# A change to a kernel

A Trainium2 kernel in raw Bass. Each change is traced through the code before it is run; then its result is given, and at the end why.

## The inputs

From the reference program:

~~~python
kernel_name = 'mk_decoder_preln_d4_seqx_r8_8d0b15'
~~~

The reference program's inputs, by name, type and shape:

~~~text
x: float32 [4, 256, 256]
ctx_1024: float32 [4, 256, 128]
fside_BxSx2_0: float32 [4, 256, 2]
L0_attn_W_qkv: float32 [768, 256]
L0_attn_W_out: float32 [256, 256]
L0_xattn_in_proj_w: float32 [256, 128]
L0_xattn_conv_w: float32 [256, 4]
L0_xattn_conv_b: float32 [256]
L0_xattn_x_proj_w: float32 [40, 256]
L0_xattn_dt_proj_w: float32 [256, 8]
L0_xattn_dt_proj_b: float32 [256]
L0_xattn_A_log: float32 [256, 16]
L0_xattn_D: float32 [256]
L0_ffn_gate_w: float32 [16, 256]
L0_ffn_w_gate: float32 [16, 176, 256]
L0_ffn_w_up: float32 [16, 176, 256]
L0_ffn_w_down: float32 [16, 256, 176]
L1_attn_wq: float32 [256, 256]
L1_attn_wk: float32 [256, 256]
L1_attn_wv: float32 [256, 256]
L1_attn_wo: float32 [256, 256]
L1_xattn_in_proj_w: float32 [256, 128]
L1_xattn_conv_w: float32 [256, 1, 4]
L1_xattn_conv_b: float32 [256]
L1_xattn_x_proj_w: float32 [40, 256]
L1_xattn_dt_proj_w: float32 [256, 8]
L1_xattn_dt_proj_b: float32 [256]
L1_xattn_A_log: float32 [256, 16]
L1_xattn_D: float32 [256]
L1_ffn_gate_w: float32 [1024, 256]
L1_ffn_up_w: float32 [1024, 256]
L1_ffn_down_w: float32 [256, 1024]
L2_attn_Wq: float32 [256, 256]
L2_attn_bq: float32 [256]
L2_attn_Wk: float32 [128, 256]
L2_attn_bk: float32 [128]
L2_attn_Wv: float32 [128, 256]
L2_attn_bv: float32 [128]
L2_attn_Wo: float32 [256, 256]
L2_attn_bo: float32 [256]
L2_attn_rand_matrix: float32 [8, 16]
L2_xattn_Wq: float32 [128, 128]
L2_xattn_bq: float32 [128]
L2_xattn_Wk: float32 [128, 128]
L2_xattn_bk: float32 [128]
L2_ffn_gate_w: float32 [8, 256]
L2_ffn_w_gate: float32 [8, 256, 176]
L2_ffn_w_up: float32 [8, 256, 176]
L2_ffn_w_down: float32 [8, 176, 256]
L2_ffn_sw_gate: float32 [256, 704]
L2_ffn_sw_up: float32 [256, 704]
L2_ffn_sw_down: float32 [704, 256]
L2_ffn_shared_gate_w: float32 [256, 1]
L3_attn_W_in: float32 [256, 256]
L3_attn_b_in: float32 [256]
L3_attn_W_decay: float32 [256, 256]
L3_attn_b_decay: float32 [256]
L3_attn_W_gate: float32 [256, 256]
L3_attn_b_gate: float32 [256]
L3_attn_W_out: float32 [256, 256]
L3_attn_b_out: float32 [256]
L3_attn_decay_bias: float32 [256]
L3_xattn_Wq: float32 [256, 256]
L3_xattn_Wkv: float32 [128, 512]
L3_xattn_Wout: float32 [256, 256]
L3_xattn_bout: float32 [256]
L3_ffn_gate_weight: float32 [64, 256]
L3_ffn_gate_up_proj: float32 [64, 192, 256]
L3_ffn_down_proj: float32 [64, 256, 96]
~~~

## The kernel

This version passes the check below. Parts that the changes do not touch are left out, as marked.

~~~python
from contextlib import ExitStack
import numpy as np
import concourse.bass as bass
from concourse import mybir
F32 = mybir.dt.float32
I32 = mybir.dt.int32
U32 = mybir.dt.uint32
BF16 = mybir.dt.bfloat16
F16 = mybir.dt.float16
ALU = mybir.AluOpType
ACT = mybir.ActivationFunctionType
AX_X = mybir.AxisListType.X
P = 128
B, S, D = 4, 256, 256
CTX = 128
T = B * S
TILES = T // P
KD = D // P
# ... lines 19 to 31 left out
        self.sem, self.made, self.turn = sem, 0, None
    def mark(self, ins):
        self.made += 1
        ins.then_inc(self.sem, 1)
    def wait(self, eng):
        eng.wait_ge(self.sem, self.made if self.turn is None else self.turn + self.made)
    def link(self, eng, ins):
        self.mark(ins)
        self.wait(eng)
class Machine:
    def __init__(self, nc, ctx, dram):
        self.nc, self.ctx, self.dram = nc, ctx, dram
# ... lines 44 to 46 left out
        self.hT = self.sb("hT", [P, KD, T])
# ... lines 48 to 51 left out
        self.psum = ctx.enter_context(nc.psum_tensor("psum", [P, 4 * PAIR], F32))
# ... lines 53 to 57 left out
        self.h_ready = self.sem("h_ready")
# ... lines 59 to 64 left out
    def sb(self, name, shape, dt=F32):
        return self.ctx.enter_context(self.nc.sbuf_tensor(name, shape, dt))
    def sem(self, name):
        if self.stage_sems is None:
            return self.ctx.enter_context(self.nc.semaphore(name))
        self.stage_sems += 1
        assert self.stage_sems <= STAGE_SEMS
        return self.ctx.enter_context(self.nc.semaphore(name, num=self.first_stage_sem + self.stage_sems - 1))
    def pair(self, i, rows=P):
# ... lines 74 to 90 left out
    def wait_weights(self, eng, group):
        eng.wait_ge(self.w_loaded[group][0], self.w_loaded[group][1])
# ... lines 93 to 98 left out
        ins = nc.vector.bn_aggr(m.moments[:, t, :], m.stats[:, t, :])
# ... lines 100 to 129 left out
        self.m, self.first = m, first
        self.names = [n for n, _ in jobs]
        self.takers = [k for _, k in jobs]
        self.filled = m.sem(label + "_filled")
# ... lines 134 to 136 left out
    def pair(self, name, rows=P):
# ... lines 138 to 147 left out
def project(m, pe, jobs, name, w, rhs, chunks, rows=P, turn=None):
# ... lines 149 to 184 left out
def linear_attention(m, n, j):
# ... lines 186 to 195 left out
    with nc.Block(name="l0_attn") as block:
        @block.sync
        def _(sp):
            m.load_weights(sp, [g for g in reversed(m.w_loaded) if g not in FIRST_WEIGHTS])
        @block.gpsimd
        def _(pool):
            norm_gpsimd(m, pool, n)
# ... lines 203 to 208 stand in the diff
                for i, x in enumerate("qkv"):
                    project(m, pe, jobs, x + str(c), wcols(w, KD * i + c), feature_rhs(m.hT), KD,
                            turn=j if c + i == 0 else None)
# ... lines 212 to 225 left out
        @block.vector
# ... lines 227 to 232 stand in the diff
                for i in range(2):
# ... lines 234 to 241 left out
                o.mark(nc.vector.tensor_tensor_scan(sums[0][:], m.w["carry"][:], r[1][:], 0.0, ALU.mult, ALU.add))
                o.mark(nc.vector.tensor_tensor_scan(sums[1][:], m.w["carry"][:], e[1][:], 0.0, ALU.mult, ALU.add))
# ... lines 244 to 251 left out
def state_space(m, layer, n):
# ... lines 253 to 265 left out
    gate = m.sb(g + "gate", [P, TILES, S])
# ... lines 267 to 270 left out
    SLOTS = 4
    bc = [m.sb(g + f"bc{i}", [P, 2, T]) for i in range(SLOTS)]
    scratch = nc.dram_tensor(g + "scratch", (X_DBL, T), F32).ap()
# ... lines 274 to 281 left out
    GROUPS = N_STATE // SLOTS
    with nc.Block(name=g + "block") as block:
        @block.sync
        def _(sp):
# ... lines 286 to 288 left out
            rows = scratch[DT_RANK:X_DBL, :].rearrange("(a n) t -> n a t", n=N_STATE)
# ... lines 290 to 370 left out
        def _(act):
# ... lines 372 to 399 left out
            with act.Fori(0, GROUPS) as i:
                for s in range(SLOTS):
                    for c in range(KD):
                        act.wait_ge(read_ready, i * (SLOTS * KD) + s * KD + c + 1)
                        at = i * SLOTS + s
# ... lines 405 to 456 left out
def softplus_tail(dve, ops, o, s, sq, p, relu, delta, delta_ready):
# ... lines 458 to 463 left out
    o.link(dve, times(p, 1.0, s, ALU.add, ALU.mult))
# ... lines 465 to 471 stand in the diff
    with eng.Fori(1, groups) as i:
        for s in range(GROUP):
# ... lines 474 to 480 stand in the diff
    K = top
    F = rows * chunks
    PAD = 8 - top
    BLOCKS = -(-((K * T + E * (P - 1)) // P) // GROUP) * GROUP
    GROUPS = BLOCKS // GROUP
    FEWEST = K * T // P // GROUP
    GONE = -2.0
# ... lines 488 to 504 stand in the diff
    turns = sb(tag + "turns", [P, GROUPS])
# ... lines 506 to 538 stand in the diff
    bank = lambda i: m.psum[:, i * 512:(i + 1) * 512]
# ... lines 540 to 546 stand in the diff
    in_ps = [bank(i)[:, 0:2 * F] for i in (2, 3)]
    gT_ps = [bank(i)[0:rows, 0:chunks * P].rearrange("p (c t) -> p c t", t=P) for i in (4, 5)]
# ... lines 549 to 560 stand in the diff
    UNITS = shared * TILES
    if shared:
        assert shared == GROUP
        s_in_ps = [bank(i)[:, 0:2 * F] for i in (0, 1)]
        s_gT_ps = bank(2)[0:rows, 0:chunks * P].rearrange("p (c t) -> p c t", t=P)
        s_y_ps = [bank(i)[:, 0:D] for i in (3, 7)]
        s_in, s_silu, s_gate, s_turned, s_gT, s_down, s_weighed, s_added = (
# ... lines 568 to 574 stand in the diff
            if t == 0:
                pe.wait_ge(in_loaded[e], 16)
# ... lines 577 to 583 stand in the diff
            v = u - 1
# ... lines 585 to 590 left out
        if u >= 2:
            t, e = divmod(u - 2, shared)
            pe.wait_ge(s_gT, u - 1)
            if t == 0:
                pe.wait_ge(down_loaded[e], 16)
# ... lines 596 to 602 stand in the diff
        act.wait_ge(shared_ready, 1)
        for u in range(UNITS + 3):
            if u < UNITS:
                act.wait_ge(s_in, u + 1)
# ... lines 607 to 634 left out
    def group_count(eng):
        eng.wait_ge(lists_ready, 2)
        return eng.value_load(more_turns[0:1, 0:1], min_val=0, max_val=GROUPS - FEWEST) + FEWEST
# ... lines 638 to 673 stand in the diff
            m.wait_weights(pool, "routing")
            if shared:
                shared_gpsimd(pool)
            groups = group_count(pool)
# ... lines 678 to 687 left out
            def gather(i, s, first):
                pool.wait_ge(token_ready, i * 2 + (1 + (s + 1) // 2 if s % 2 == 0 else (s + 1) // 2))
                pool.sem_inc(may_gather, 1)
                if not first:
# ... lines 692 to 698 stand in the diff
            for s in range(GROUP):
# ... lines 700 to 705 left out
            for c in range(K):
                if c < K - 1:
                    last = pool.value_load(last_block[0:1, c:c + 1], min_val=0, max_val=BLOCKS - 1)
# ... lines 709 to 719 left out
        def _(pe):
# ... lines 721 to 728 left out
            ins.then_inc(routed_ready, 1)
# ... lines 730 to 736 stand in the diff
                nc.tensor.matmul(counts, lhsT=m.w["ones"][:], rhs=before[:, TILES, :], start=True,
# ... lines 738 to 744 stand in the diff
                pe.wait_ge(tokens_ready, c + 1)
# ... lines 746 to 767 left out
                                       stop=True)
# ... lines 769 to 778 stand in the diff
                        ins = nc.tensor.transpose(xT_ps[s % 2][:, k, :], x[s % GROUP][:, k * P:(k + 1) * P], m.ident[:])
# ... lines 780 to 791 stand in the diff
                    d = s - 2
                    pe.wait_ge(gate_done, base + (d + 1))
                    if not first or d >= 2:
                        pe.wait_ge(gT_ready, base + (d - 1))
                    for c in range(chunks):
                        ins = nc.tensor.transpose(gT_ps[d % 2][:, c, :], gated[d % 2][:, c * rows:(c + 1) * rows],
                                                  m.ident[:])
# ... lines 799 to 816 stand in the diff
                gate = logits[:, :, routed:R].rearrange("p t o -> p (t o)")
                nc.scalar.activation(open_gate[:], gate, ACT.Sigmoid).then_inc(shared_ready, 1)
                shared_scalar(act)
# ... lines 820 to 826 stand in the diff
                    if not first or s >= 2:
                        act.wait_ge(in_done, base + (s - 1))
                    nc.scalar.activation(xT[s % 2][:], xT_ps[s % 2], ACT.Copy).then_inc(xT_ready, 1)
                if (not first or s >= 1) and (not last or s < 1):
                    d = s - 1
                    act.wait_ge(in_done, base + (d + 1))
                    if not first or d >= 2:
                        act.wait_ge(gate_done, base + (d - 1))
                    nc.scalar.activation(silu[d % 2][:], in_ps[d % 2][:, 0:F], ACT.Silu).then_inc(silu_done, 1)
                if not first:
# ... lines 837 to 862 stand in the diff
            o.mark(nc.vector.tensor_scalar(limits[:], iota[:, 0:TILES], float(P), None, ALU.mult))
# ... lines 864 to 869 stand in the diff
            dve.wait_ge(exps, 1)
# ... lines 871 to 883 left out
            for t in range(TILES):
                o.link(dve, nc.vector.tensor_tensor(before[:, t + 1, :], before[:, t, :], goes[:, t, :], ALU.add))
# ... lines 886 to 914 stand in the diff
            o.link(dve, nc.vector.tensor_scalar(block_of[:], block_of[:], ROUND, None, ALU.add))
            o.link(dve, nc.vector.tensor_scalar(block_of[:], block_of[:], ROUND, None, ALU.subtract))
            nc.vector.tensor_reduce(latest[:], block_of[:], AX_X, ALU.max).then_inc(latest_ready, 1)
            o.mark(nc.vector.tensor_copy(block16[:], block_of[:]))
            o.link(dve, nc.vector.scalar_tensor_tensor(out=lane16[:], in0=block_of[:], scalar=-float(P), in1=slot[:],
                                                       op0=ALU.mult, op1=ALU.add))
# ... lines 921 to 932 stand in the diff
            nc.vector.tensor_copy(token_of[:, 0:BLOCKS], table).then_inc(table_ready, 1)
            o.link(dve, nc.vector.tensor_copy(slot_index[:], slot[:]))
            dve.wait_ge(latest_turned, 1)
            nc.vector.tensor_reduce(last_block[:], latest_rows.rearrange("o (c p) -> o c p", p=P), AX_X, ALU.max).then_inc(
                last_ready, 1)
            groups = group_count(dve)
            dve.sem_inc(y_ready, 1)
            def step(base, s, first, last):
                if (not first or s >= 2) and (not last or s < 2):
                    d = s - 2
                    dve.wait_ge(g_turned, base + (d + 1))
                    if not first or d >= 2:
                        dve.wait_ge(down_done, base + (d - 1))
                    nc.vector.tensor_copy(gatedT[d % 2][:], gT_ps[d % 2]).then_inc(gT_ready, 1)
                if (not first or s >= 1) and (not last or s < 1):
                    d = s - 1
                    dve.wait_ge(silu_done, base + (d + 1))
                    if not first or d >= 2:
                        dve.wait_ge(g_turned, base + (d - 1))
                    nc.vector.tensor_tensor(gated[d % 2][:], silu[d % 2][:], in_ps[d % 2][:, F:2 * F],
                                            ALU.mult).then_inc(gate_done, 1)
                if not first or s >= 3:
                    d = s - 3
# ... lines 956 to 962 stand in the diff
                if floor is not None:
                    o.link(dve, nc.vector.tensor_scalar(row[:], row[:], floor, None, ALU.max))
# ... lines 965 to 971 stand in the diff
                if c:
                    dve.wait_ge(accumulated, (c - 1) * TILES + t + 1)
# ... lines 974 to 976 left out
def rotate(m, dve, jobs, name, swapped, cos, sin, tmp, out, bias=(None, None)):
    nc, o = m.nc, m.dve_order
    for x, table, t, b in ((name, cos, tmp[0], bias[0]), (swapped, sin, tmp[1], bias[1])):
        jobs.wait_filled(dve, x)
        src = jobs.pair(x).rearrange("p (b s) -> p b s", s=S)
# ... lines 982 to 988 left out
class Attention:
    LAG = 16
    BLOCK = 8
# ... lines 992 to 996 left out
    def __init__(self, m, tag, heads, causal):
# ... lines 998 to 1001 left out
        self.rows = len(self.Q_PARTS) * self.hd
# ... lines 1003 to 1009 left out
        sb, sem = m.sb, lambda s: m.sem(tag + s)
# ... lines 1011 to 1025 left out
        self.scratch = m.nc.dram_tensor(tag + "parts", (2, 3, KD, P, T), BF16).ap()
        self.ident = sb(tag + "ident", [P, P], BF16)
        if causal:
            self.after = sb(tag + "after", [P, P], BF16)
# ... lines 1030 to 1037 left out
        self.loaded = [sem(f"loaded{i}") for i in range(len(self.SPANS))]
        self.neg_loaded = m.neg_sems[tag]
        self.slots = [x for s in range(self.n + 40) for x in self.slots_of(s)]
    def slots_of(self, s):
        n, blocks = self.n, self.n // self.BLOCK
        found = []
# ... lines 1044 to 1055 left out
    def bank(self, i):
        return self.m.psum[:, i * 512:(i + 1) * 512]
# ... lines 1058 to 1081 left out
    def load(self, eng, i, c, x):
        base, tile = (64 * c, 0) if self.sides == 2 else (0, c * self.hpc)
        cols = slice(self.SPANS[i][0] * S, self.SPANS[i][1] * S)
        for r, part in enumerate((self.Q_PARTS, self.K_PARTS)[x]):
            rows = slice(base + r * self.hd, base + (r + 1) * self.hd)
            src = self.scratch[x, part, c].rearrange("(h f) t -> f h t", f=self.hd)
            eng.dma_start(self.packed["qk"[x]][rows, tile:tile + self.hpc, cols], src[:, :, cols]).then_inc(self.loaded[i], 16)
# ... lines 1089 to 1139 left out
        step = self.sides
# ... lines 1141 to 1229 left out
        last = n // self.BLOCK - 1
# ... lines 1231 to 1261 left out
        last = ("outT", B - 1)
# ... lines 1263 to 1311 left out
        tables = [w(x)[:].unsqueeze(1).to_broadcast([P, B, S]) for x in ("cos", "sin")]
# ... lines 1313 to 1315 left out
        tables = [t[:].rearrange("p (b s) -> p b s", s=S) for t in turns]
# ... lines 1317 to 1404 left out
            def turn(i):
                x = ("q", "k")[i % 2] + str(i // 2)
                rotate(m, dve, jobs, x, x + "s", tables[0], tables[1], tmp,
                       a.rotated[i % 2].rearrange("p (b s) -> p b s", s=S))
                dve.sem_inc(a.rot_ready, 1)
# ... lines 1410 to 1436 left out
    chunks = [("q", 0), ("q", 1), ("k", 0)]
# ... lines 1438 to 1449 left out
    weight = [m.pair(3)[:, 0:HPC * HPC].rearrange("p (k q) -> p k q", q=HPC), m.sb(tag + "weight1", [P, HPC, HPC])[:]]
# ... lines 1451 to 1727 left out
                o.link(dve, nc.vector.tensor_tensor(d, d, m.w["carry"][:], ALU.mult))
# ... lines 1729 to 1735 left out
    blocks = x.rearrange("p (b e) -> p b e", e=MX_BLOCK)
# ... lines 1737 to 1739 left out
    blocks = lambda a: a.rearrange("p (b e) -> p b e", e=MX_BLOCK)
    n = x.shape[-1] // MX_BLOCK
    spread = lambda a: a.unsqueeze(2).to_broadcast([P, n, MX_BLOCK])
    o.link(eng, nc.vector.tensor_reduce(scale, blocks(x), AX_X, ALU.max, apply_absolute_value=True))
# ... lines 1744 to 1749 left out
    ins = ops.tensor_tensor(x, x, work, ALU.subtract)
# ... lines 1751 to 1761 left out
    gateT, upT = (m.sb(tag + x + "T", [P, KD, INNER]) for x in ("gate", "up"))
# ... lines 1763 to 1767 left out
    silu = m.sb(tag + "silu", [P, INNER])
# ... lines 1769 to 1815 left out
            def turn(t):
                pe.wait_ge(inner_rounded, t + 1)
                if t:
                    pe.wait_ge(innerT_ready, t)
                for f in range(KI):
                    ins = nc.tensor.transpose(m.pair(2)[:, f * P:(f + 1) * P], inner[:, f * P:(f + 1) * P], m.ident[:])
                ins.then_inc(inner_turned, 1)
# ... lines 1823 to 1906 left out
def weights(m):
# ... lines 1908 to 1915 left out
    m.ident = m.w["ident"]
    m.ctxT = m.w["ctxT"]
# ... lines 1918 to 1925 stand in the diff
    "l0f_": [("l0f_router", [P, KD, 16])],
# ... lines 1927 to 1936 left out
             ("l3a_out_b", [P, D])],
# ... lines 1938 to 1954 stand in the diff
            @block.sync
            def _(sp):
                sp.dma_start(m.resid[:], dram["x"]).then_inc(loaded_x, 16)
# ... lines 1958 to 1961 left out
                nc.gpsimd.memset(m.minus_half[:], -0.5)
# ... lines 1963 to 1978 stand in the diff
# ... lines 1979 to 2003 left out
def constants():
    c = {}
    c["ident"] = np.eye(P, dtype=np.float32)
    carry = np.ones((P, T), np.float32)
    carry[:, ::S] = 0
    c["carry"] = carry
    c["iota"] = np.broadcast_to(np.arange(P, dtype=np.float32), (P, P)).copy()
# ... lines 2011 to 2016 stand in the diff
    inv = (np.float32(10000.0) ** (-(np.arange(0, 16, 2, dtype=np.float32) / np.float32(16)))).astype(np.float32)
# ... lines 2018 to 2026 left out
    axis, which = f % 8 // 4, f % 4 // 2
# ... lines 2028 to 2095 left out
    gate = np.concatenate([i["L2_ffn_w_gate"], cut(i["L2_ffn_sw_gate"])])
# ... lines 2097 to 2108 left out
    dram = {n: nc.dram_tensor("in_" + n, a.shape, mybir.dt.from_np(a.dtype), kind="ExternalInput").ap()
            for n, a in arrays.items()}
# ... lines 2111 to 2115 left out
~~~

## The check

Each version is built for the chip and then run in the instruction-level simulator with its race detector on. The run must end, and the outputs must be finite and agree with the reference within bounds. A version can fail by a data race, a semaphore race, a deadlock, NaN or inf, wrong values, a read of memory that it has not written, or a refusal by the build. The simulator fills memory that was never written with NaN and refuses most reads of bytes that still belong to an earlier tile.

## Change 1, to the kernel above

~~~diff
--- before.py
+++ after.py
@@ -203,6 +203,7 @@
         @block.tensor
         def _(pe):
             m.wait_weights(pe, "consts")
+            m.wait_weights(pe, "spans")
             norm_tensor(m, pe, n)
             m.wait_weights(pe, "l0_attn")
             for c in range(KD):
@@ -227,6 +228,7 @@
         def _(dve):
             o = m.dve_order
             norm_vector(m, dve, n)
+            m.wait_weights(dve, "spans")
             m.wait_weights(dve, "consts")
             for c in range(KD):
                 dve.wait_ge(jobs.emptied["scalar"], 2 * c + 2)
@@ -465,7 +467,9 @@
     times(p, 2.0, relu, ALU.mult, ALU.add, out=delta).then_inc(delta_ready, 1)
 ROUTED_BY = 9
 GROUP = 4
-BACKS = 3 * TILES
+BACKS_OF = {"l0f_": 3 * TILES, "l2f_": 2 * TILES, "l3f_": 2 * TILES}
+EXPERTS_PER_WORD = 64
+EVERY_EXPERT = sum(EXPERTS_PER_WORD ** k for k in range(GROUP))
 def by_steps(eng, groups, step, lag):
     for s in range(GROUP):
         step(0, s, True, False)
@@ -474,7 +478,7 @@
             step(i * GROUP, s, False, False)
     for s in range(lag):
         step(groups * GROUP, s, False, True)
-def experts(m, n, j, tag, routed, top, rows, chunks, ahead, shared=0, normalize=False, floor=None):
+def experts(m, n, j, tag, routed, top, rows, chunks, shared=0, normalize=False, floor=None):
     nc = m.nc
     E = routed
     R = routed + (1 if shared else 0)
@@ -488,17 +492,18 @@
     sb, sem = m.sb, lambda s: m.sem(tag + s)
     router, iota, token = m.w[tag + "router"], m.w["iota"], m.w["token"]
     ring = lambda name, shape, count, dt=F32: [sb(tag + f"{name}{i}", shape, dt) for i in range(count)]
-    combine = sb(tag + "combine", [P, TILES, E])
     probs = sb(tag + "probs", [P, TILES, routed + PAD])
-    rest = sb(tag + "rest", [P, TILES, routed + PAD])
+    combine = probs
+    spare = sb(tag + "spare", [P, (3 * TILES + 1) * (routed + PAD)]) if shared else m.hT[:].rearrange("p k t -> p (k t)")
+    W = routed + PAD
+    rest = spare[:, 0:TILES * W].rearrange("p (t e) -> p t e", e=W)
+    goes = spare[:, TILES * W:TILES * (W + E)].rearrange("p (t e) -> p t e", e=E)
+    before = spare[:, TILES * (W + E):TILES * (W + 2 * E) + E].rearrange("p (t e) -> p t e", e=E)
+    over = spare[:, TILES * (W + E):TILES * (W + 2 * E)].rearrange("p (e t) -> p e t", t=TILES)
+    slots = spare[:, TILES * (W + E):TILES * (W + 2 * E)].rearrange("p (t e) -> p t e", e=E)
     best = sb(tag + "best", [P, TILES, 8])
     row = sb(tag + "row", [P, TILES])
-    goes = sb(tag + "goes", [P, TILES, E])
-    before = sb(tag + "before", [P, TILES + 1, E])
     number = sb(tag + "number", [P, TILES, E])
-    slots = sb(tag + "slots", [P, TILES, E])
-    picked = [sb(tag + f"picked{i}", [P, TILES, E]) for i in range(2)]
-    over = sb(tag + "over", [P, E, TILES])
     blocks, ends, starts = (sb(tag + s, [P, E]) for s in ("blocks", "ends", "starts"))
     limits = sb(tag + "limits", [P, TILES])
     earlier = sb(tag + "earlier", [P, TILES])
@@ -506,33 +511,35 @@
     slot, weight, block_of = (sb(tag + s, [P, K, TILES]) for s in ("slot", "weight", "block_of"))
     slot_index = sb(tag + "slot_index", [P, K, TILES], U32)
     owner, groups_f = sb(tag + "owner", [P, 1]), sb(tag + "groups_f", [P, 1])
-    owners_diag = sb(tag + "owners_diag", [P, P])
-    owners = sb(tag + "owners", [1, P], I32)
+    words = sb(tag + "words", [1, 2, GROUPS + 1], I32)
     more_turns = sb(tag + "more_turns", [1, 1], I32)
     latest = sb(tag + "latest", [P, K])
     last_block = sb(tag + "last_block", [1, K], I32)
     counting = sb(tag + "counting", [P, P, TILES], F16)
     block16, lane16 = (sb(tag + s, [P, K, TILES], F16) for s in ("block16", "lane16"))
     number16 = sb(tag + "number16", [P, TILES], F16)
-    lane_hot = ring("lane_hot", [P, P, TILES], 2, F16)
-    block_hot = ring("block_hot", [P, BLOCKS, TILES], 2, F16)
+    tables = sb(tag + "tables", [P, max(2 * (P + BLOCKS) * TILES, 4 * GROUP * D)], F16)
+    lane_hot = [tables[:, i * P * TILES:(i + 1) * P * TILES].rearrange("p (l t) -> p l t", t=TILES) for i in range(2)]
+    block_hot = [tables[:, (2 * P + i * BLOCKS) * TILES:(2 * P + (i + 1) * BLOCKS) * TILES].rearrange("p (b t) -> p b t", t=TILES)
+                 for i in range(2)]
+    picked = [tables[:, i * P * TILES:i * P * TILES + 2 * TILES * E].bitcast(F32).rearrange("p (t e) -> p t e", e=E)
+              for i in range(2)]
     token_of = sb(tag + "token_of", [P, BLOCKS + 2], U32)
     token_now = ring("token_now", [P, 2], 2, U32)
     open_gate = sb(tag + "open_gate", [P, TILES]) if shared else None
     shared_y = ring("shared_y", [P, D], 2) if shared else None
     up = ring("up", [P, F], 2) if shared else None
-    x = ring("x", [P, D], GROUP)
+    x, y = ([tables[:, 2 * i * D:2 * (i + 1) * D].bitcast(F32) for i in range(k * GROUP, (k + 1) * GROUP)] for k in range(2))
     xT = ring("xT", [P, KD, P], 2)
-    w_in = sb(tag + "w_in", [P, ahead, KD, 2 * F])
-    w_down = sb(tag + "w_down", [rows, ahead, chunks, D])
-    place = lambda b: b & (ahead - 1)
-    shared_place = lambda e: ahead - shared + e
+    w_in = sb(tag + "w_in", [P, routed + shared, KD, 2 * F])
+    w_down = sb(tag + "w_down", [rows, routed + shared, chunks, D])
     silu = ring("silu", [P, F], 2)
     gated = ring("gated", [P, F], 2)
     gatedT = ring("gatedT", [rows, chunks, P], 2)
-    y = ring("y", [P, D], GROUP)
     hT_rows = m.hT[:].rearrange("p k (t d) -> p (k t) d", d=D)
-    back = [b[:] for b in ring("back", [P, D], TILES)] + [b[:, t, :] for b in (m.h, hT_rows) for t in range(TILES)]
+    BACKS = BACKS_OF[tag]
+    back = [b[:, t, :] for b in (m.h, hT_rows) for t in range(TILES)] + [
+        b[:] for b in ring("back", [P, D], BACKS - 2 * TILES)]
     h_rows = nc.dram_tensor(tag + "h_rows", (T, D), F32).ap()
     y_rows = nc.dram_tensor(tag + "y_rows", (BLOCKS * P, D), F32).ap()
     y_groups = y_rows.rearrange("(g b p) d -> g b p d", b=GROUP, p=P)
@@ -540,7 +547,7 @@
     logits = bank(4)[:, 0:TILES * R].rearrange("p (t e) -> p t e", e=R)
     rank = bank(5)[:, 0:TILES * E]
     counts = bank(6)[:, 0:E]
-    owner_row = bank(6)[:, 0:P]
+    owner_words = m.psum[0:1, 6 * 512:6 * 512 + 2 * (GROUPS + 1)].rearrange("o (i g) -> o i g", g=GROUPS + 1)
     table = bank(4)[:, 0:BLOCKS]
     latest_rows = m.psum[0:1, 5 * 512:5 * 512 + K * P]
     xT_ps = [bank(i)[:, 0:D].rearrange("p (k t) -> p k t", t=P) for i in (0, 1)]
@@ -549,12 +556,12 @@
     y_ps = [bank(i)[:, 0:D] for i in (6, 7)]
     (routed_ready, less_max, exps, shared_ready, goes_ready, counted, owner_ready, owners_filled, lists_ready,
      lanes_ready, tokens_ready, tabled, table_ready, h_stored, token_ready, x_turned, xT_ready,
-     in_done, silu_done, gate_done, g_turned, gT_ready, down_done, y_ready, filled, may_gather, may_load,
+     in_done, silu_done, gate_done, g_turned, gT_ready, down_done, y_ready, there, may_gather, there_for,
      accumulated, latest_ready, latest_turned, last_ready) = (
         sem(s) for s in ("logits", "less_max", "exps", "shared", "goes", "counted", "owner", "owners_filled",
                          "lists", "lanes", "tokens", "tabled", "table", "h_stored", "token", "x_turned",
-                         "xT", "in_done", "silu", "gate", "g_turned", "gT", "down_done", "y", "filled",
-                         "may_gather", "may_load", "accumulated", "latest", "latest_turned", "last"))
+                         "xT", "in_done", "silu", "gate", "g_turned", "gT", "down_done", "y", "there",
+                         "may_gather", "there_for", "accumulated", "latest", "latest_turned", "last"))
     in_loaded, down_loaded, y_stored = (
         [sem(f"{s}{i}") for i in range(GROUP)] for s in ("in_loaded", "down_loaded", "y_stored"))
     x_loaded, back_loaded = m.gather_sems[tag]
@@ -568,7 +575,7 @@
             sem(s) for s in ("s_in", "s_silu", "s_gate", "s_turned", "s_gT", "s_down", "s_weighed", "s_added"))
     EARLIER = 16 if shared else 0
     def source(name, e):
-        return m.dram[tag + name][bass.ds(e, 1)].rearrange("o p x -> (o p) x")
+        return m.dram[tag + name][e]
     def shared_tensor(pe, u):
         if u < UNITS:
             t, e = divmod(u, shared)
@@ -577,7 +584,7 @@
             if u >= 2:
                 pe.wait_ge(s_silu, u - 1)
             for k in range(KD):
-                ins = nc.tensor.matmul(s_in_ps[u % 2], lhsT=m.hT[:, k, t * P:(t + 1) * P], rhs=w_in[:, shared_place(e), k, :],
+                ins = nc.tensor.matmul(s_in_ps[u % 2], lhsT=m.hT[:, k, t * P:(t + 1) * P], rhs=w_in[:, routed + e, k, :],
                                        start=(k == 0), stop=(k == KD - 1))
             ins.then_inc(s_in, 1)
         if 1 <= u <= UNITS:
@@ -596,7 +603,7 @@
             if e == 0 and t >= 2:
                 pe.wait_ge(s_weighed, t - 1)
             for c in range(chunks):
-                ins = nc.tensor.matmul(s_y_ps[t % 2], lhsT=gatedT[u % 2][:, c, :], rhs=w_down[:, shared_place(e), c, :],
+                ins = nc.tensor.matmul(s_y_ps[t % 2], lhsT=gatedT[u % 2][:, c, :], rhs=w_down[:, routed + e, c, :],
                                        start=(e == 0 and c == 0), stop=(e == shared - 1 and c == chunks - 1))
             ins.then_inc(s_down, 1)
     def shared_scalar(act):
@@ -638,36 +645,25 @@
     with nc.Block(name=tag + "block") as block:
         @block.sync
         def _(sp):
+            def load(e, k):
+                sp.dma_start(w_in[:, e, :, :].rearrange("p c x -> p (c x)"), source("w_in", e)).then_inc(in_loaded[k], 16)
+                sp.dma_start(w_down[:, e, :, :].rearrange("p c x -> p (c x)"), source("w_down", e)).then_inc(down_loaded[k], 16)
+            def arrived(e):
+                done = e // GROUP * 16 + 16 + EARLIER
+                sp.wait_ge(in_loaded[e % GROUP], done)
+                sp.wait_ge(down_loaded[e % GROUP], done)
+                sp.sem_inc(there, 1)
             for e in range(shared):
-                at = shared_place(e)
-                sp.dma_start(w_in[:, at, :, :].rearrange("p c x -> p (c x)"), source("w_in", routed + e)).then_inc(in_loaded[e], 16)
-                sp.dma_start(w_down[:, at, :, :].rearrange("p c x -> p (c x)"), source("w_down", routed + e)).then_inc(
-                    down_loaded[e], 16)
-            sp.wait_ge(m.h_ready, TILES * (n + 1))
-            sp.dma_start(h_rows.rearrange("(t p) d -> p t d", p=P), m.h[:]).then_inc(h_stored, 16)
-            with sp.Fori(FEWEST, GROUPS) as i:
-                sp.dma_start(y_groups[bass.ds(i, 1)].rearrange("o b p d -> p (o b) d"),
-                             m.h[:, 0:GROUP, :]).then_inc(filled, 16)
-            groups = group_count(sp)
-            def step(base, s, first, last):
-                e = sp.value_load(owners[0:1, bass.ds(base + s, 1)], min_val=0, max_val=E - 1)
-                for w, name, used, loaded in ((w_in, "w_in", in_done, in_loaded), (w_down, "w_down", down_done, down_loaded)):
-                    if first and shared and base + s >= ahead - shared:
-                        sp.wait_ge(s_in if w is w_in else s_down, UNITS - shared + s + 1)
-                    if not first:
-                        sp.wait_ge(used, base + (s - ahead + 1))
-                        sp.sem_inc(may_load, 1)
-                    if not first or base or shared:
-                        sp.wait_ge(loaded[s], base * (16 // GROUP) + (16 if shared else 0))
-                    sp.sem_inc(may_load, 1)
-                    sp.dma_start(w[:, bass.ds(place(base + s), 1), :, :].rearrange("p o c x -> p (o c x)"), source(name, e)).then_inc(
-                        loaded[s], 16)
-            for g in range(ahead // GROUP):
-                for s in range(GROUP):
-                    step(g * GROUP, s, True, False)
-            with sp.Fori(ahead // GROUP, groups) as i:
-                for s in range(GROUP):
-                    step(i * GROUP, s, False, False)
+                load(routed + e, e)
+            for e in range(E):
+                if e >= GROUP:
+                    arrived(e - GROUP)
+                elif shared:
+                    sp.wait_ge(in_loaded[e], EARLIER)
+                    sp.wait_ge(down_loaded[e], EARLIER)
+                load(e, e % GROUP)
+            for e in range(E - GROUP, E):
+                arrived(e)
         @block.gpsimd
         def _(pool):
             norm_gpsimd(m, pool, n)
@@ -692,7 +688,7 @@
                     pool.wait_ge(x_turned, i * GROUP + (s - GROUP + 1))
                     pool.sem_inc(may_gather, 1)
                 nc.gpsimd.indirect_dma_start(
-                    x[s][:], None, h_rows, bass.IndirectOffsetOnAxis(ap=token_now[s // 2][:, s % 2:s % 2 + 1], axis=0)).then_inc(
+                    x[s], None, h_rows, bass.IndirectOffsetOnAxis(ap=token_now[s // 2][:, s % 2:s % 2 + 1], axis=0)).then_inc(
                         x_loaded[s], 16)
                 if s % 2:
                     next_tokens(i, s, first)
@@ -730,7 +726,7 @@
             m.wait_weights(pe, "routing")
             def count():
                 pe.wait_ge(goes_ready, 1)
-                nc.tensor.matmul(rank, lhsT=m.w["earlier"][:], rhs=goes[:].rearrange("p t e -> p (t e)"),
+                nc.tensor.matmul(rank, lhsT=m.w["earlier"][:], rhs=goes.rearrange("p t e -> p (t e)"),
                                  start=True, stop=False)
                 nc.tensor.matmul(rank, lhsT=m.w["ones"][:], rhs=before[:, 0:TILES, :].rearrange("p t e -> p (t e)"),
                                  start=False, stop=True)
@@ -738,7 +734,7 @@
                                  stop=True).then_inc(counted, 1)
             def list_owners():
                 pe.wait_ge(owner_ready, 1)
-                nc.tensor.matmul(owner_row, lhsT=m.w["ones"][:], rhs=owners_diag[:], start=True,
+                nc.tensor.matmul(owner_words, lhsT=owner[:], rhs=m.w["packing"][:, :, 0:GROUPS + 1], start=True,
                                  stop=True).then_inc(owners_filled, 1)
             def list_tokens(c):
                 pe.wait_ge(lanes_ready, c + 1)
@@ -769,10 +765,15 @@
             ins.then_inc(latest_turned, 1)
             groups = group_count(pe)
             pe.wait_ge(table_ready, 1)
-            def step(base, s, first, last):
-                turn = lambda d: base * (16 // GROUP) + ((s - d) // GROUP + 1) * 16 + (EARLIER if d else 0)
+            def experts_of(i):
+                found = []
+                for k in range(2):
+                    word = pe.value_load(words[0:1, k, bass.ds(i, 1)], min_val=0, max_val=(E - 1) * EVERY_EXPERT)
+                    found.append([(word >> 6 * s) & (E - 1) for s in range(GROUP)])
+                return found
+            def step(base, s, first, last, owners):
                 if not last:
-                    pe.wait_ge(x_loaded[s % GROUP], turn(0))
+                    pe.wait_ge(x_loaded[s % GROUP], base * (16 // GROUP) + (s // GROUP + 1) * 16)
                     if not first or s >= 2:
                         pe.wait_ge(xT_ready, base + (s - 1))
                     for k in range(KD):
@@ -780,12 +781,14 @@
                     ins.then_inc(x_turned, 1)
                 if (not first or s >= 1) and (not last or s < 1):
                     d = s - 1
+                    e = owners[0][s]
+                    pe.wait_ge(there, e + 1)
+                    pe.sem_inc(there_for, 1)
                     pe.wait_ge(xT_ready, base + (d + 1))
-                    pe.wait_ge(in_loaded[d % GROUP], turn(1))
                     if not first or d >= 2:
                         pe.wait_ge(gate_done, base + (d - 1))
                     for k in range(KD):
-                        ins = nc.tensor.matmul(in_ps[d % 2], lhsT=xT[d % 2][:, k, :], rhs=w_in[:, bass.ds(place(base + d), 1), k, :].rearrange("p o x -> p (o x)"),
+                        ins = nc.tensor.matmul(in_ps[d % 2], lhsT=xT[d % 2][:, k, :], rhs=w_in[:, bass.ds(e, 1), k, :].rearrange("p o x -> p (o x)"),
                                                start=(k == 0), stop=(k == KD - 1))
                     ins.then_inc(in_done, 1)
                 if (not first or s >= 2) and (not last or s < 2):
@@ -799,18 +802,29 @@
                     ins.then_inc(g_turned, 1)
                 if not first or s >= 3:
                     d = s - 3
+                    e = owners[1][s]
                     pe.wait_ge(gT_ready, base + (d + 1))
-                    pe.wait_ge(down_loaded[d % GROUP], turn(3))
                     if not first or d >= 2:
                         pe.wait_ge(y_ready, base + d)
                     for c in range(chunks):
-                        ins = nc.tensor.matmul(y_ps[d % 2], lhsT=gatedT[d % 2][:, c, :], rhs=w_down[:, bass.ds(place(base + d), 1), c, :].rearrange("p o x -> p (o x)"),
+                        ins = nc.tensor.matmul(y_ps[d % 2], lhsT=gatedT[d % 2][:, c, :], rhs=w_down[:, bass.ds(e, 1), c, :].rearrange("p o x -> p (o x)"),
                                                start=(c == 0), stop=(c == chunks - 1))
                     ins.then_inc(down_done, 1)
-            by_steps(pe, groups, step, 3)
+            owners = experts_of(0)
+            for s in range(GROUP):
+                step(0, s, True, False, owners)
+            with pe.Fori(1, groups) as i:
+                owners = experts_of(i)
+                for s in range(GROUP):
+                    step(i * GROUP, s, False, False, owners)
+            owners = experts_of(groups)
+            for s in range(3):
+                step(groups * GROUP, s, False, True, owners)
         @block.scalar
         def _(act):
             norm_scalar(m, act, j)
+            act.wait_ge(m.h_ready, TILES * (n + 1))
+            act.dma_start(h_rows.rearrange("(t p) d -> p t d", p=P), m.h[:]).then_inc(h_stored, 16)
             act.wait_ge(less_max, 1)
             nc.scalar.activation(probs[:, :, 0:routed], probs[:, :, 0:routed], ACT.Exp).then_inc(exps, 1)
             if shared:
@@ -820,7 +834,6 @@
             for s in range(GROUP):
                 act.sem_inc(y_stored[s], 16)
             groups = group_count(act)
-            act.wait_ge(filled, (GROUPS - FEWEST) * 16)
             def step(base, s, first, last):
                 if not last:
                     act.wait_ge(x_turned, base + (s + 1))
@@ -837,26 +850,25 @@
                     d = s - 4
                     act.wait_ge(y_ready, base + (d + 2))
                     dst = y_rows.rearrange("(b p) d -> b p d", p=P)[bass.ds(base + d, 1)].rearrange("o p d -> (o p) d")
-                    act.dma_start(dst, y[d % GROUP][:]).then_inc(y_stored[d % GROUP], 16)
+                    act.dma_start(dst, y[d % GROUP]).then_inc(y_stored[d % GROUP], 16)
             by_steps(act, groups, step, 4)
         @block.vector
         def _(dve):
             o = m.dve_order
             def pick(src, dst):
                 for c in range(K):
-                    o.mark(nc.vector.scalar_tensor_tensor(out=picked[c % 2][:], in0=number[:], scalar=float(c + 1),
-                                                          in1=src[:], op0=ALU.is_equal, op1=ALU.mult))
+                    o.mark(nc.vector.scalar_tensor_tensor(out=picked[c % 2], in0=number[:], scalar=float(c + 1),
+                                                          in1=src, op0=ALU.is_equal, op1=ALU.mult))
                     if c:
                         dve.wait_ge(o.sem, o.made - 1)
-                        o.mark(nc.vector.tensor_reduce(dst[:, c - 1, :], picked[(c - 1) % 2][:], AX_X, ALU.add))
+                        o.mark(nc.vector.tensor_reduce(dst[:, c - 1, :], picked[(c - 1) % 2], AX_X, ALU.add))
                         o.wait(dve)
                 o.wait(dve)
-                o.link(dve, nc.vector.tensor_reduce(dst[:, K - 1, :], picked[(K - 1) % 2][:], AX_X, ALU.add))
+                o.link(dve, nc.vector.tensor_reduce(dst[:, K - 1, :], picked[(K - 1) % 2], AX_X, ALU.add))
             norm_vector(m, dve, n)
             m.wait_weights(dve, "routing")
             m.wait_weights(dve, "consts")
             o.mark(nc.vector.memset(probs[:, :, routed:], -1.0))
-            o.mark(nc.vector.memset(before[:, 0, :], 0.0))
             o.mark(nc.vector.memset(token_of[:, BLOCKS:], 0.0))
             o.mark(nc.vector.tensor_copy(counting[:], iota[:].unsqueeze(2).to_broadcast([P, P, TILES])))
             o.mark(nc.vector.tensor_copy(number16[:], token[:]))
@@ -864,6 +876,7 @@
             o.mark(nc.vector.tensor_scalar(earlier[:], iota[:, 0:TILES], float(K), None, ALU.mult))
             o.mark(nc.vector.tensor_scalar(turns[:], iota[:, 0:GROUPS], float(GROUP), None, ALU.mult))
             dve.wait_ge(routed_ready, 1)
+            o.mark(nc.vector.memset(before[:, 0, :], 0.0))
             o.link(dve, nc.vector.tensor_reduce(row[:], logits[:, :, 0:routed], AX_X, ALU.max))
             nc.vector.tensor_tensor(probs[:, :, 0:routed], logits[:, :, 0:routed],
                                     row[:].unsqueeze(2).to_broadcast([P, TILES, routed]), ALU.subtract).then_inc(less_max, 1)
@@ -886,29 +899,28 @@
             dve.sem_inc(goes_ready, 1)
             o.link(dve, nc.vector.tensor_tensor(combine[:, :, 0:routed], probs[:, :, 0:routed], goes[:, :, 0:routed],
                                                 ALU.mult))
-            flat = lambda a: a[:].rearrange("p t e -> p (t e)")
-            o.link(dve, nc.vector.tensor_tensor_scan(flat(number), flat(goes), flat(goes), 0.0, ALU.add, ALU.max))
+            flat = lambda a: a.rearrange("p t e -> p (t e)")
+            o.link(dve, nc.vector.tensor_tensor_scan(flat(number[:]), flat(goes), flat(goes), 0.0, ALU.add, ALU.max))
             o.link(dve, nc.vector.tensor_tensor(number[:], number[:], earlier[:].unsqueeze(2).to_broadcast([P, TILES, E]),
                                                 ALU.subtract))
-            o.link(dve, nc.vector.tensor_tensor(number[:], number[:], goes[:], ALU.mult))
+            o.link(dve, nc.vector.tensor_tensor(number[:], number[:], goes, ALU.mult))
             dve.wait_ge(counted, 1)
-            o.link(dve, nc.vector.tensor_tensor(over[:], counts.unsqueeze(2).to_broadcast([P, E, TILES]),
+            o.link(dve, nc.vector.tensor_tensor(over, counts.unsqueeze(2).to_broadcast([P, E, TILES]),
                                                 limits[:].unsqueeze(1).to_broadcast([P, E, TILES]), ALU.is_gt))
-            o.link(dve, nc.vector.tensor_reduce(blocks[:], over[:], AX_X, ALU.add))
+            o.link(dve, nc.vector.tensor_reduce(blocks[:], over, AX_X, ALU.add))
             o.link(dve, nc.vector.tensor_tensor_scan(ends[:], blocks[:], blocks[:], 0.0, ALU.add, ALU.max))
             o.link(dve, nc.vector.tensor_scalar(starts[:], ends[:], token[:, 0:1], None, ALU.is_le))
             o.link(dve, nc.vector.tensor_reduce(owner[:], starts[:], AX_X, ALU.add))
-            o.link(dve, nc.vector.tensor_scalar(owner[:], owner[:], float(E - 1), None, ALU.min))
-            nc.vector.tensor_scalar(owners_diag[:], m.ident[:], owner[:, 0:1], None, ALU.mult).then_inc(owner_ready, 1)
+            nc.vector.tensor_scalar(owner[:], owner[:], float(E - 1), None, ALU.min).then_inc(owner_ready, 1)
             o.link(dve, nc.vector.tensor_scalar(turns[:], turns[:], ends[:, E - 1:E], None, ALU.is_lt))
             o.link(dve, nc.vector.tensor_reduce(groups_f[:], turns[:], AX_X, ALU.add))
             o.link(dve, nc.vector.tensor_scalar(more_turns[:, 0:1], groups_f[0:1, :], float(FEWEST), None, ALU.subtract))
             dve.sem_inc(lists_ready, 1)
             dve.wait_ge(owners_filled, 1)
-            nc.vector.tensor_copy(owners[:], owner_row[0:1, :]).then_inc(lists_ready, 1)
+            nc.vector.tensor_copy(words[:], owner_words).then_inc(lists_ready, 1)
             o.link(dve, nc.vector.tensor_tensor(starts[:], ends[:], blocks[:], ALU.subtract))
             o.link(dve, nc.vector.tensor_scalar(starts[:], starts[:], float(P), None, ALU.mult))
-            o.link(dve, nc.vector.tensor_tensor(slots[:], rank.rearrange("p (t e) -> p t e", e=E),
+            o.link(dve, nc.vector.tensor_tensor(slots, rank.rearrange("p (t e) -> p t e", e=E),
                                                 starts[:].unsqueeze(1).to_broadcast([P, TILES, E]), ALU.add))
             pick(slots, slot)
             o.link(dve, nc.vector.tensor_scalar(block_of[:], slot[:], 1.0 / P, -(P - 1) / (2.0 * P), ALU.mult, ALU.add))
@@ -921,12 +933,12 @@
             for c in range(K):
                 if c >= 2:
                     dve.wait_ge(tabled, c - 1)
-                o.mark(nc.vector.tensor_tensor(block_hot[c % 2][:], counting[:, 0:BLOCKS, :],
+                o.mark(nc.vector.tensor_tensor(block_hot[c % 2], counting[:, 0:BLOCKS, :],
                                                block16[:, c, :].unsqueeze(1).to_broadcast([P, BLOCKS, TILES]), ALU.is_equal))
-                nc.vector.tensor_tensor(lane_hot[c % 2][:], counting[:], lane16[:, c, :].unsqueeze(1).to_broadcast([P, P, TILES]),
+                nc.vector.tensor_tensor(lane_hot[c % 2], counting[:], lane16[:, c, :].unsqueeze(1).to_broadcast([P, P, TILES]),
                                         ALU.is_equal).then_inc(lanes_ready, 1)
                 dve.wait_ge(o.sem, o.made)
-                nc.vector.tensor_tensor(block_hot[c % 2][:], block_hot[c % 2][:],
+                nc.vector.tensor_tensor(block_hot[c % 2], block_hot[c % 2],
                                         number16[:].unsqueeze(1).to_broadcast([P, BLOCKS, TILES]), ALU.mult).then_inc(
                                             tokens_ready, 1)
             dve.wait_ge(tabled, K)
@@ -956,7 +968,7 @@
                     dve.wait_ge(down_done, base + (d + 1))
                     if not first:
                         dve.wait_ge(y_stored[d % GROUP], base * (16 // GROUP) + (d // GROUP + 1) * 16)
-                    nc.vector.tensor_copy(y[d % GROUP][:], y_ps[d % 2]).then_inc(y_ready, 1)
+                    nc.vector.tensor_copy(y[d % GROUP], y_ps[d % 2]).then_inc(y_ready, 1)
             by_steps(dve, groups, step, 3)
             if normalize:
                 o.link(dve, nc.vector.tensor_reduce(row[:], combine[:, :, 0:routed], AX_X, ALU.add))
@@ -965,7 +977,7 @@
                 o.link(dve, nc.vector.reciprocal(row[:], row[:]))
                 o.link(dve, nc.vector.tensor_tensor(combine[:, :, 0:routed], combine[:, :, 0:routed],
                                                     row[:].unsqueeze(2).to_broadcast([P, TILES, routed]), ALU.mult))
-            pick(combine, weight)
+            pick(combine[:, :, 0:E], weight)
             for q in range(K * TILES):
                 c, t = divmod(q, TILES)
                 dve.wait_ge(back_loaded[q % BACKS], q // BACKS * 16 + 16)
@@ -1918,8 +1930,10 @@
 SSM_WEIGHTS = (("in", [P, D]), ("conv", [P, KD, D_CONV]), ("conv_b", [P, KD]), ("x", [P, KD, X_DBL]),
                ("dt", [DT_RANK, D]), ("dt_b", [P, KD]), ("a", [P, KD, N_STATE]), ("d", [P, KD]))
 WEIGHTS = {
-    "consts": [("ident", [P, P]), ("carry", [P, T]), ("ctxT", [P, T])],
-    "routing": [("iota", [P, P]), ("token", [P, TILES]), ("earlier", [P, P]), ("ones", [P, P])],
+    "consts": [("ident", [P, P])],
+    "spans": [("carry", [P, T]), ("ctxT", [P, T])],
+    "routing": [("iota", [P, P]), ("token", [P, TILES]), ("earlier", [P, P]), ("ones", [P, P]),
+                ("packing", [P, 2, P // GROUP + 1])],
     "l0_attn": [("l0_qkv", [P, KD, 3 * D]), ("l0_out", [P, KD, D])],
     "l0s_": [("l0s_" + name, shape) for name, shape in SSM_WEIGHTS],
     "l1s_": [("l1s_" + name, shape) for name, shape in SSM_WEIGHTS],
@@ -1938,17 +1952,17 @@
     "l3x_": [("l3x_q", [P, KD, 2 * D]), ("l3x_k", [P, 1, 2 * D]), ("l3x_v", [P, 1, D]), ("l3x_o", [P, KD, D]),
              ("l3x_o_b", [P, D]), ("l3x_freq", [2, P]), ("l3x_pos", [2, T])],
 }
-WEIGHT_ORDER = [(12, "consts"), (12, "routing"), (12, "l3f_"), (10, "l3x_"), (9, "l3a_"), (8, "l2f_"), (7, "l2x_"),
+WEIGHT_ORDER = [(12, "consts"), (12, "routing"), (12, "l3f_"), (10, "spans"), (10, "l3x_"), (9, "l3a_"), (8, "l2f_"), (7, "l2x_"),
                 (6, "l2a_"), (4, "l1s_"), (3, "l1a_"), (2, "l0f_"), (1, "l0s_"), (0, "l0_attn")]
-FIRST_WEIGHTS = ("consts", "l0_attn")
+FIRST_WEIGHTS = ("consts", "spans", "l0_attn")
 def decoder(nc, dram, out):
     with ExitStack() as ctx:
         m = Machine(nc, ctx, dram)
         weights(m)
         loaded_x = m.sem("loaded_x")
         m.gather_sems = {tag: ([m.sem(tag + f"x_loaded{i}") for i in range(GROUP)],
-                               [m.sem(tag + f"back_loaded{i}") for i in range(min(BACKS, top * TILES))])
-                         for tag, top in (("l0f_", 6), ("l2f_", 2), ("l3f_", 4))}
+                               [m.sem(tag + f"back_loaded{i}") for i in range(backs)])
+                         for tag, backs in BACKS_OF.items()}
         m.neg_sems = {tag: [m.sem(tag + f"neg_loaded{i}") for i in range(2)] for tag in ("l1a_", "l3x_")}
         stored = m.sem("stored")
         with nc.Block(name="load_x") as block:
@@ -1963,16 +1977,16 @@
         stages = [
             lambda n, j: linear_attention(m, n, j),
             lambda n, j: state_space(m, 0, n),
-            lambda n, j: experts(m, n, j, "l0f_", routed=16, top=6, rows=88, chunks=2, ahead=16),
+            lambda n, j: experts(m, n, j, "l0f_", routed=16, top=6, rows=88, chunks=2),
             lambda n, j: softmax_attention(m, n, j, "l1a_", heads=16, causal=True),
             lambda n, j: state_space(m, 1, n),
             lambda n, j: mx_feed_forward(m, n, j),
             lambda n, j: feature_attention(m, n, j),
             lambda n, j: context_mixing(m, n, j),
-            lambda n, j: experts(m, n, j, "l2f_", routed=8, top=2, rows=88, chunks=2, ahead=16, shared=4, normalize=True),
+            lambda n, j: experts(m, n, j, "l2f_", routed=8, top=2, rows=88, chunks=2, shared=4, normalize=True),
             lambda n, j: gated_recurrence(m, n, j),
             lambda n, j: softmax_attention(m, n, j, "l3x_", heads=32, causal=False),
-            lambda n, j: experts(m, n, j, "l3f_", routed=64, top=4, rows=96, chunks=1, ahead=32, normalize=True, floor=1e-12),
+            lambda n, j: experts(m, n, j, "l3f_", routed=64, top=4, rows=96, chunks=1, normalize=True, floor=1e-12),
         ]
         first = nc.free_semaphores[0]
         m.first_stage_sem = first
@@ -2011,6 +2025,12 @@
     c["token"] = (np.arange(P)[:, None] + P * np.arange(TILES)[None, :]).astype(np.float32)
     c["earlier"] = np.triu(np.ones((P, P), np.float32), 1)
     c["ones"] = np.ones((P, P), np.float32)
+    c["packing"] = np.zeros((P, 2, P // GROUP + 1), np.float32)
+    for i, ahead in enumerate((1, 3)):
+        for b in range(P):
+            word, digit = divmod(b + ahead, GROUP)
+            if word <= P // GROUP:
+                c["packing"][b, i, word] = EXPERTS_PER_WORD ** digit
     f = np.arange(P)
     c["causal"] = np.where(np.arange(P)[None, :] > np.arange(P)[:, None], np.float32(-1e30), np.float32(0))
     step = np.arange(S, dtype=np.float32)
~~~

### Trace

1. The diff, hunk by hunk.
 - l0_attn: PE and DVE also wait for the weight group "spans".
 - - Globals: `BACKS_OF`, `EXPERTS_PER_WORD = 64` and `EVERY_EXPERT` appear; the parameter `ahead` goes.
 - Buffers: `combine` is `probs`. `rest`, `goes`, `before`, `over`, `slots` become views of `spare` (m.hT, or own memory when shared). `lane_hot`, `block_hot`, `picked`, `x`, `y` become views of `tables`. `w_in` and `w_down` hold every expert. `back` starts with m.h, then hT.
 - PSUM bank 6: `owner_words` replaces `owner_row`.
 - Semaphores: `there` and `there_for` replace `filled` and `may_load`.
 - SP: static loads of all experts; the fill of y_rows goes; the h_rows store moves to ACT.
 - PE: unpacks experts from `words`, waits on `there`.
 - DVE: the `before` memset moves after `routed_ready`; operands follow the views.
 - Weights: "consts" is split, "packing" is added, `gather_sems` are resized.

2. "spans". DVE waits for it in l0_attn before both scans that read `m.w["carry"]`. It is in `FIRST_WEIGHTS`, so that block's SP loop does not load it a second time. Its order number is 10, the same as l3x_, so it outlives the attention stages, and the printed lines of `experts` read neither carry nor ctxT.

3. `spare` over m.hT (l0f, l3f). Could DVE overwrite hT while the router reads it? The first write, `memset(before[:, 0, :], 0.0)`, now follows `dve.wait_ge(routed_ready, 1)`, which the logits matmuls raise. MATMULs complete in program order per the Trainium skill's TensorE page, so every router read is finished. Size at l3f: W = 64 + 4 = 68, and the end is 8·(68+128)+64 = 1632 words of 2048. At l2f the own buffer holds 25·14 = 350 words against 8·30+8 = 248.

4. `before`, `over` and `slots` share words. PE reads `before` and `goes` in `count()`, whose last matmul raises `counted`; DVE writes `over` after `wait_ge(counted, 1)`. `slots` follows the linked reduce of `over`. `before` has TILES+1 rows, and neither alias exceeds it. The memset of row 0 is only marked, but the later links wait on the accumulated order count before `goes_ready` rises.

5. `combine = probs`. The product with `goes` is in place, elementwise and linked. The pad columns keep −1, but `pick(combine[:, :, 0:E], weight)` leaves them out, and `normalize` sums only 0:routed. Lines 871 to 883 are left out; the names they can read, `rest` and `goes`, still exist as views.

6. `tables`. At l3f: 2·(128+96)·8 = 3584 against 4096 fp16 elements. Lane tables are 0..1023 and 1024..2047; block tables start at 2048. `picked[1]` for E=64 is 1024..2047, exactly fitting. x occupies 0..2047, y 2048..4095.
 - First `pick(slots, slot)`: its last reduce is linked before the hot tables are written.
 - x: the gather needs tokens from `token_of`, copied after `dve.wait_ge(tabled, K)`, so PE has finished with the tables. The lines that copy to `token_now` are left out.
 - y: DVE itself waits for `tabled` before its steps.
 - Last `pick(combine, weight)` overwrites x. DVE has by then met the last `down_done`; PE's transposes of x precede that matmul on PE and complete in order. y, still being stored by ACT, lies above 2047, so that DMA is not disturbed.

7. Packed owners. Contraction is over 128 partitions, M=1, N=2·(GROUPS+1), at most 50. Word g, row 0, digit s comes from b+1 = 4g+s, hence b = 4g+s−1, the block of `d = s - 1`. Row 1 gives 4g+s−3.
 - First trip: g=0, s=1 takes block 0 for w_in; s=3 takes block 0 for w_down.
 - Middle: g=5, s=0 takes 19 and 17.
 - Tail: g=groups, s=0 takes 4·groups−1; s=0..2 take the last three for w_down. `words` has GROUPS+1 columns, so index `groups` exists.
 - Largest word: 63·266305 = 16777215, below 2^24, so fp32 holds it exactly. `packing` has 33 columns and needs at most 25.
 Could a block past the end yield expert E? `float(E - 1), None, ALU.min` caps it.

8. Bank 6. DVE reads `counts` before it raises `owner_ready`. PE writes `y_ps[0]` in that bank only after `group_count(pe)` waits for `lists_ready` 2, the second increment coming from the copy into `words`. That wait also orders `value_load` of `words`.

9. SP loads. For e = 4, `arrived(0)` waits for in_loaded[0] ≥ 16 and down_loaded[0] ≥ 16, raises `there` to 1, then load(4, 0). For e = 63, `arrived(59)` waits for 59//4·16+16 = 240. The tail covers 60..63. Only one DMA is in flight per semaphore, the condition that the Trainium skill's DMA page sets for trusting a multiple of 16. With shared experts the first 16 is awaited before reuse and `EARLIER` enters `done`. PE's `wait_ge(in_loaded[e], 16)` for shared weights remains a monotone wait.

10. `pe.wait_ge(there, e + 1)` covers w_in and w_down, since `arrived` waits for both. The w_down use comes two steps after the same block's w_in use on the same PE. All increments of `there` are SP's, in sequence. No slot is reused, so the removed waits on `in_done`, `s_in` and their kin protect nothing now. SP depends on no other engine: no cycle.

11. h_rows store on ACT waits for `h_ready` first and raises `h_stored` as before. `back[0]` is m.h; its gather comes after token gathers that read h_rows, so the store is complete. hT's table views died before `table_ready`.

12. Removed fill. Are unwritten y_rows read? Slots point only into blocks counted by `blocks`, all below groups·4, and those are stored by ACT. ACT's wait on `filled` ordered only the removed writes. The wait lines for `last_block` are partly left out. A reader that judged the whole DRAM source would object, but the addresses are row indices.

13. `back_loaded` lengths 24, 16, 16 equal BACKS; the ring for l2f and l3f has zero members. `q % BACKS` and `q // BACKS * 16 + 16` agree. The reuse wait in the gather is left out.

14. Space at l3f, bytes per partition. w_in 64·2·192·4 = 98304; w_down 65536; hT and h 16384, with resid taken as 8192; counting 2048; tables 8192; probs 2176; number 2048; xT 2048; silu and gated 1536; gatedT 1024. Small tiles: best 256, row 32, E-wide 768, limits and earlier 64, slot group 512, owner pair 8, words 200, scalars 36, fp16 lists 144, token_of and token_now 408, turns 96, together 2524. Weights: four squares 2048, token 32, packing 264, router 512, together 2856. Sum: 212868 against about 208 KiB. Norm statistics and other persistent tiles are not printed; moments and stats could cost a few hundred bytes. The Trainium skill's SBUF page gives only "about" 208 KiB, so this cannot be closed either way.

15. Weighing: every ordering traced closes. The riskiest new access is the final `picked` over x, closed by DVE's last `dve.wait_ge(down_done, base + (d + 1))`. The main remaining danger is a refusal for SBUF space at l3f, not shown by the printed totals. The forecast is a pass, with that reservation.

Verdict before the run: it passes the check (chance of passing: 66 in 100).

### Result

The version was refused by the build.

~~~text
AssertionError: ran out of SBUF while allocating tensor l3f_gatedT0 (dt.float32[96, 1, 128]); need 512B, have 384B (base=228960, top=229344)
  line 1989, in <lambda>: lambda n, j: experts(m, n, j, "l3f_", routed=64, top=4, rows=96, chunks=1, normalize=True, floor=1e-12),
  line 538, in experts: gatedT = ring("gatedT", [rows, chunks, P], 2)
  line 494, in <lambda>: ring = lambda name, shape, count, dt=F32: [sb(tag + f"{name}{i}", shape, dt) for i in range(count)]
  line 66, in sb: return self.ctx.enter_context(self.nc.sbuf_tensor(name, shape, dt))
~~~

## Trying a fix

At l3f the allocator stands at base=228960 under top=229344: 384 bytes remain, while `gatedT0` needs 512 and `gatedT1` another 512, so the pair is 640 short. The `back` ring that follows is empty there. The change set this off by keeping all 64 experts resident: `w_in` takes 98304 bytes and `w_down` 65536. Step 14 left this total open. The repair must free at least 640 bytes by l3f and keep the experts resident. `counting` (128·8 fp16, 2048 bytes) is read only while the hot tables are built; the two `xT` tiles (2·2·128 fp32, 2048 bytes) are written only after `x_turned`, which PE raises after `table_ready`. Their printed uses never overlap, so `xT` can be views of `counting`, as `x` and `y` already are of `tables`.

~~~diff
--- before.py
+++ after.py
@@ -531,5 +531,6 @@
     up = ring("up", [P, F], 2) if shared else None
     x, y = ([tables[:, 2 * i * D:2 * (i + 1) * D].bitcast(F32) for i in range(k * GROUP, (k + 1) * GROUP)] for k in range(2))
-    xT = ring("xT", [P, KD, P], 2)
+    xT = [counting[:].rearrange("p l t -> p (l t)")[:, 2 * i * KD * P:2 * (i + 1) * KD * P].bitcast(F32).rearrange(
+        "p (k t) -> p k t", t=P) for i in range(2)]
     w_in = sb(tag + "w_in", [P, routed + shared, KD, 2 * F])
     w_down = sb(tag + "w_down", [rows, routed + shared, chunks, D])
@@ -840,5 +841,5 @@
                     if not first or s >= 2:
                         act.wait_ge(in_done, base + (s - 1))
-                    nc.scalar.activation(xT[s % 2][:], xT_ps[s % 2], ACT.Copy).then_inc(xT_ready, 1)
+                    nc.scalar.activation(xT[s % 2], xT_ps[s % 2], ACT.Copy).then_inc(xT_ready, 1)
                 if (not first or s >= 1) and (not last or s < 1):
                     d = s - 1
~~~

Dropping the separate `xT` ring frees 2048 bytes against 640 missing, leaving 1408. The new order closes: DVE's last reads of `counting` precede `lanes_ready` and `tokens_ready`, PE's table matmuls follow, then `table_ready`, `x_turned` and ACT's first write of `xT`. The left-out shared steps likely use neither name. The larger risk is a fault the refusal hid, such as the gathers from `y_rows` without the removed fill. A pass is more likely. Chance of passing: 75 in 100.

The patched version passed the check.

The run confirms that the 2048 bytes freed let stage l3f build, and that `xT` over `counting` passes the check, so the patch cures the fault; the patched version was not run on a chip. It gives up no part of the change and adds no wait. The forecast guessed that the left-out shared steps use neither name; the pass bears out only that the sharing holds there. No second fault showed.

## Why change 1 failed

The rule that decides is the allocator's limit, which the build's message states: every tile still held, and the next one, must end at or below the top. The Trainium skill's SBUF page, with 224 KiB active and about 208 KiB after a 16 KiB scratch, agrees if that scratch lies inside the base. Before the change `ahead=32` protected these lines: `w_in` and `w_down` held 32 experts, 81920 bytes instead of 163840.

On a chip. The build refuses this version, so no program exists and nothing reaches a chip.

The trace in hindsight. Step 14 reached the place and drew the wrong conclusion. Its sum of 212868 recounts correctly and leaves next to nothing under about 208 KiB. It then wrote that "moments and stats could cost a few hundred bytes" and still held that "this cannot be closed either way". The printed `m.moments[:, t, :]`, `m.stats[:, t, :]` and `nc.gpsimd.memset(m.minus_half[:], -0.5)` show tiles outside the sum; a few hundred bytes exceed what is left, so by the step's own figures the likely result was a refusal.

The message fits. Its base less the trace's sum without `gatedT` (211844) is 17116, which is 16384 plus 732; reading these as scratch plus uncounted tiles and rounding is an inference. Step 15 then weighed a likely overflow as a reservation.

Step 12 closed the removed fill by asserting that the addresses are row indices, without a rule for how a gather from partly unwritten y_rows is checked. The patched version leaves the fill out and passes, so the check accepts it on these inputs. The same run raised no objection to the order that steps 3, 4, 6, 8 and 9 to 11 traced.

To carry over. When a change enlarges what a stage holds in SBUF, add up in bytes every tile that is held there, and treat a remaining margin smaller than the tiles known to be missing from the sum as a refusal.
